# Patch embedding, rotary attention, and gated attention experts over images

A Trainium2 kernel in raw Bass, and a series of changes to it. Each change is traced through the code, then its result is given.

The kernel runs one program per engine and orders the programs only by counted semaphores. Pixels are embedded into `h`, then four rotary attention steps run, then a router computes gates, and eight experts of four attention steps each add their gated outputs to `h`. A step handles 16 images as eight pairs: the tensor engine forms Q, K and V in the two `proj` banks, products for the row maxima in `maxb`, scores in `scb` and weighted values in `valb`. The scalar engine prepares Q, copies V into `VP` and takes exponentials; the vector engine prepares K, reduces maxima, normalizes into `ON` and adds outputs; the Pool engine builds `maxdiag`. The sync engine loads weights and gates and regroups `ON` into `OT` by DMA.

## The inputs

The reference program's inputs, by name, type and shape:

~~~text
x: float32 [64, 3, 96, 96]
L0_tok_W: float32 [256, 768]
L0_tok_b: float32 [256]
L0_attn_w_qkv: float32 [256, 768]
L0_attn_w_out: float32 [256, 256]
L0_attn_b_out: float32 [256]
L0_ffn_rW1: float32 [128, 256]
L0_ffn_rb1: float32 [128]
L0_ffn_ln_g: float32 [128]
L0_ffn_ln_b: float32 [128]
L0_ffn_rW2: float32 [8, 128]
L0_ffn_rb2: float32 [8]
L0_ffn_qW: float32 [8, 256, 256]
L0_ffn_qb: float32 [8, 256]
L0_ffn_kW: float32 [8, 256, 256]
L0_ffn_kb: float32 [8, 256]
L0_ffn_vW: float32 [8, 256, 256]
L0_ffn_vb: float32 [8, 256]
L0_ffn_oW: float32 [8, 256, 256]
L0_ffn_ob: float32 [8, 256]
~~~

## The kernel

This version passes the check below. Parts that the changes do not touch are left out, as marked.

~~~python
from contextlib import ExitStack
import numpy as np
import concourse.bass as bass
from concourse import mybir
F32 = mybir.dt.float32
BF16 = mybir.dt.bfloat16
U32 = mybir.dt.uint32
ALU = mybir.AluOpType
ACT = mybir.ActivationFunctionType
AX = mybir.AxisListType.X
IMAGES, CHANNELS, SIDE, PATCH = 64, 3, 96, 16
GRID = SIDE // PATCH
T = GRID * GRID
D = 256
HEADS, HD = 16, 16
NE = 8
RH = 128
P = 128
KC = D // P
BATCH = 16
NB = IMAGES // BATCH
PAIRS = BATCH // 2
HALF = PAIRS * T
TOK = BATCH * T
HG, HH = 4, 4
HT = HH * T
SLOT = 64
PAD = SLOT - T
S2 = NB
FC = CHANNELS * PATCH * PATCH // P
RT = 96
NT = NB * TOK // RT
EPS = 1e-5
CONSTS = {}
# ... lines 35 to 39 left out
CW = _at
def constants():
    t = np.zeros((P, CW), np.float32)
    row = np.arange(P)
    def put(name, a):
        lo, hi = CONSTS[name]
        t[:, lo:hi] = a
# ... lines 47 to 60 left out
    put("iota", np.tile(np.arange(NE), NT)[None])
# ... lines 62 to 64 left out
def build(nc, pixels, tokW, tokB, wqkv1, wrot1, wout1, bout1, rW1, rvecs, rW2, rb2, wts, qkb, vb, oW, ob, table, out):
    with ExitStack() as ctx:
        def sb(name, shape, dt=F32):
            return ctx.enter_context(nc.sbuf_tensor(name, shape, dt))
        gate_dram = nc.dram_tensor("gate_dram", (NE, NB, 2, HALF), F32).ap()
        ct = sb("ct", [P, CW])
        def const(name, rows=P):
            lo, hi = CONSTS[name]
            return ct[0:rows, lo:hi]
# ... lines 74 to 96 left out
        QH = sb("QH", [P, 2, HG, PAIRS, HT])
        KP = sb("KP", [P, 2, HG, PAIRS, P])
        KH = sb("KH", [P, 2, HG, PAIRS, HT], BF16)
        QP = sb("QP", [P, 2, HG, PAIRS, P], BF16)
        Kb = sb("Kb", [P, HALF], BF16)
        VP = sb("VP", [P, PAIRS, HEADS, HD, 2])
# ... lines 103 to 108 left out
        ON = sb("ON", [P, HH, PAIRS, T])
        OT = sb("OT", [P, KC, TOK])
        rope_a, rope_b = sq[:, 0].rearrange("p (t n) -> p t n", t=2), sq[:, 1].rearrange("p (t n) -> p t n", t=2)
        rope_q, rope_k = std[:, 0], std[:, 1]
        def room(tile, t, n):
            return tile[:, t].rearrange("p g n t -> p (g n t)")[:, 0:n]
        xpix = [room(QH, t, FC * TOK).rearrange("p (c n) -> p c n", c=FC) for t in range(2)]
        oW_all = room(KP, 0, NE * KC * D).rearrange("p (e c n) -> p e c n", e=NE, c=KC)
        tokw = room(KP, 1, FC * D).rearrange("p (c n) -> p c n", c=FC)
        gatesT = room(QH, 0, NB * TOK)[0:NE]
        r = room(QH, 1, NB * TOK)
        rsq = room(QH, 1, 2 * NB * TOK)[:, NB * TOK:]
        KH_room = KH[0:RT, 1].rearrange("p g n t -> p (g n t)").bitcast(F32)
        _at = [0]
        def small(*shape, dt=F32):
            n = int(np.prod(shape))
            a = KH_room[:, _at[0]:_at[0] + n]
            _at[0] += n
            a = a.bitcast(U32) if dt == U32 else a
            return a if len(shape) == 1 else a.rearrange("p (a b) -> p a b", a=shape[0]) if len(shape) == 2 else \
                a.rearrange("p (a b c) -> p a b c", a=shape[0], b=shape[1])
        lg, rs = small(4, NT, NE), small(4, NT)
        top, topi, topf = small(NT, 8), small(NT, 8, dt=U32), small(NT, 8)
        gsel, gates = small(2, NT, NE), small(NT, NE)
        bank = [ctx.enter_context(nc.psum_tensor(f"bank{i}", [P, 512], F32)) for i in range(8)]
        proj, maxb, scb, valb = bank[0:2], bank[2:4], bank[4:6], bank[6:8]
        S = {n: ctx.enter_context(nc.semaphore(n)) for n in (
            "small_loaded oW_loaded rope_w_loaded cast_done zeroed bias_masked obcol_mm obcol_copied obias_tr obias_made "
            "x_loaded patch_done h_ready mean_done centered squared var_done std_ready rstd_ready normed "
            "bias_ready q_done q_free k_done k_free rope_part rope_q_ready rope_k_ready k_prep "
            "v_done v_free gate_loaded0 gate_loaded1 "
            "max_mm max_ready maxdiag_ready score_done exp_done pv_done rsum_ready scale_ready o_ready "
            "ot_loaded out_done out_added wqk_loaded wv_loaded wo_loaded "
            "r_done r_ready rmean_done rcentered rsquared rvar_done rstd_done rrstd r_normed r_relu logit_done gstep gexp "
            "gates_ready gtr_done gtr_copied gate_stored gobias_done gobias_added out_stored").split()}
        block = ctx.enter_context(nc.Block())
        NSMALL = 10
        half = lambda i: slice(i * HALF, (i + 1) * HALF)
        by_token = lambda a: a.rearrange("p (n t) -> p n t", t=T)
        def step(e, b):
            return S2 + e * NB + b
        @block.sync
        def _(sp):
            def load(dst, src, s):
                sp.dma_start(dst, src).then_inc(S[s], 16)
            load(tokw, tokW, "small_loaded")
            load(xpix[0], pixels[0], "x_loaded")
            for dst, src in ((ct[:], table), (tokb[:], tokB), (rvec[:], rvecs), (rw1[:], rW1), (rw2[:], rW2), (rb2_row[:], rb2),
                             (bias_all[:, :, 16:24], qkb), (vbT[:], vb), (ob_nat[:], ob)):
                load(dst, src, "small_loaded")
            sp.wait_ge(S["x_loaded"], 16)
            load(xpix[1], pixels[1], "x_loaded")
            load(oW_all, oW, "oW_loaded")
            load(wqk[:, 0], wqkv1[:, :, 0:D], "rope_w_loaded")
            load(wqk[:, 1], wqkv1[:, :, D:2 * D], "rope_w_loaded")
            load(wv[:], wqkv1[:, :, 2 * D:3 * D], "rope_w_loaded")
            load(wo[:], wout1, "rope_w_loaded")
            load(wrot[:], wrot1, "rope_w_loaded")
            load(bout[:], bout1, "rope_w_loaded")
            for b in range(2, NB):
                sp.wait_ge(S["x_loaded"], b * 16)
                sp.wait_ge(S["patch_done"], (b - 2) * 4 + 4)
                load(xpix[b % 2], pixels[b], "x_loaded")
            def regroup(s):
                sp.wait_ge(S["o_ready"], s * PAIRS + PAIRS)
                for i in range(2):
                    for x_ in range(2):
                        src = ON[i:i + 127:2].rearrange("p (c x) n t -> p x c (n t)", x=2)[:, x_]
                        load(OT[x_ * 64:(x_ + 1) * 64, :, half(i)], src, "ot_loaded")
            def load_gates(e, b):
                for i in range(2):
                    src = gate_dram[bass.ds(e, 1), b, i] if not isinstance(e, int) else gate_dram[e:e + 1, b, i]
                    load(gate_rep[i:i + 127:2, b % 2].rearrange("p n t -> p (n t)"), src.partition_broadcast(64).rearrange("q o n -> q (o n)"),
                         f"gate_loaded{b % 2}")
            def matrix(e, t):
                if isinstance(e, int):
                    return wts[e, :, t]
                return wts[bass.ds(e, 1)].rearrange("o p t c n -> p (o t) c n")[:, t]
            for b in range(NB):
                regroup(b)
            load(wqk[:, 0], matrix(0, 0), "wqk_loaded")
            load(wqk[:, 1], matrix(0, 1), "wqk_loaded")
            load(wv[:], matrix(0, 2), "wv_loaded")
            sp.wait_ge(S["out_done"], NB * 4)
            load(wo[:], matrix(0, 3), "wo_loaded")
            sp.wait_ge(S["gtr_copied"], NB * 2)
            load(gate_dram.rearrange("e b i n -> e (b i n)"), gatesT, "gate_stored")
            sp.wait_ge(S["gate_stored"], 16)
            load_gates(0, 0)
            def expert(e, last):
                for b in range(NB):
                    s = step(e, b)
                    if isinstance(e, int) and e == 0 and b == 0:
                        load_gates(e, 1)
                    else:
                        regroup(s - 1)
                        if b < NB - 1:
                            load_gates(e, b + 1)
                        elif not last:
                            load_gates(e + 1, 0)
                    if b == 0 and not (isinstance(e, int) and e == 0):
                        sp.wait_ge(S["out_done"], s * 4)
                        load(wo[:], matrix(e, 3), "wo_loaded")
                    if b == NB - 2 and not last:
                        sp.wait_ge(S["q_done"], (s + 1) * HG + HG)
                        sp.wait_ge(S["k_done"], (s + 1) * HG + HG)
                        load(wqk[:, 0], matrix(e + 1, 0), "wqk_loaded")
                        load(wqk[:, 1], matrix(e + 1, 1), "wqk_loaded")
                    if b == NB - 1 and not last:
                        sp.wait_ge(S["v_done"], s * PAIRS + PAIRS)
                        load(wv[:], matrix(e + 1, 2), "wv_loaded")
            expert(0, False)
# ... lines 221 to 224 left out
            for b in range(NB):
                sp.wait_ge(S["out_added"], step(NE - 1, b) * 4 + 4)
                load(out[b], h[:, b], "out_stored")
            sp.wait_ge(S["out_stored"], NB * 16)
        @block.tensor
        def _(pe):
            mm = nc.tensor.matmul
            ident = const("ident")
            def product(o, pairs):
                for k, (lhsT, rhs) in enumerate(pairs):
                    last = mm(o, lhsT, rhs, start=(k == 0), stop=(k == len(pairs) - 1))
                return last
            def patches(b):
                pe.wait_ge(S["x_loaded"], b * 16 + 16)
                for j in range(4):
                    i, m = j // 2, j % 2
                    if b:
                        pe.wait_ge(S["h_ready"], (b - 1) * 4 + j + 1)
                    product(bank[j][:, 0:HALF], [(tokw[:, c, m * P:(m + 1) * P], xpix[b % 2][:, c, half(i)]) for c in range(FC)])\
                        .then_inc(S["patch_done"], 1)
            def means(n, b):
                for i in range(2):
                    u = n * 8 + b * 2 + i
                    if n == 0:
                        pe.wait_ge(S["h_ready"], b * 4 + i * 2 + 2)
                    else:
                        pe.wait_ge(S["out_added"], b * 4 + 4)
                    if u >= 2:
                        pe.wait_ge(S["centered"], (u - 1) * 2)
                    product(bank[4 + i][:, 0:HALF], [(const("mean_d"), h[:, b, c, half(i)]) for c in range(KC)])\
                        .then_inc(S["mean_done"], 1)
            def variances(n, b):
                for i in range(2):
                    u = n * 8 + b * 2 + i
                    pe.wait_ge(S["squared"], u + 1)
                    if u >= 2:
                        pe.wait_ge(S["std_ready"], u - 1)
                    product(bank[6 + i][:, 0:HALF], [(const("mean_d"), sq[:, c, half(i)]) for c in range(KC)])\
                        .then_inc(S["var_done"], 1)
            def output_bias():
                pe.wait_ge(S["oW_loaded"], 16)
                for m in range(KC):
                    for e in range(NE):
                        last = product(bank[7][:, 400 + m * NE + e:401 + m * NE + e],
                                       [(oW_all[:, e, c, m * P:(m + 1) * P], vbT[:, c, e:e + 1]) for c in range(KC)])
                last.then_inc(S["obcol_mm"], 1)
                pe.wait_ge(S["obcol_copied"], 1)
                for m in range(KC):
                    last = nc.tensor.transpose(bank[7][0:NE, m * P:(m + 1) * P], obias_col[:, m, :], ident)
                last.then_inc(S["obias_tr"], 1)
                pe.wait_ge(S["obias_made"], 1)
# ... lines 276 to 278 left out
            for k in range(1, NB + 2):
# ... lines 280 to 283 left out
                if k >= 2:
                    variances(0, k - 2)
            def project_qk(s, b, g, rope, waits):
                if g == 0:
                    if rope:
                        pe.wait_ge(S["normed"], b * 4 + 4)
                        if b == 0:
                            pe.wait_ge(S["rope_w_loaded"], 6 * 16)
                    elif b == 0:
                        pe.wait_ge(S["wqk_loaded"], (s - S2) * (32 // NB) + 32)
                for t, (done, wait) in enumerate(zip(("q_done", "k_done"), waits)):
                    if wait:
                        pe.wait_ge(S[wait[0]], wait[1])
                    for w, o in ((wqk[:, t], proj[t]), (wrot[:, :, t * D:(t + 1) * D], maxb[t]))[:2 if rope else 1]:
                        for i in range(2):
                            last = product(o[i * 64:(i + 1) * 64, 0:HALF],
                                           [(w[:, c, g * 64:(g + 1) * 64], xn[:, b, c, half(i)]) for c in range(KC)])
                    last.then_inc(S[done], 1)
            def project_v(s, b, p, rope, wait):
                if wait:
                    pe.wait_ge(S[wait[0]], wait[1])
                if p == 0 and b == 0 and not rope:
                    pe.wait_ge(S["wv_loaded"], (s - S2) * (16 // NB) + 16)
                for i in range(2):
                    at = i * HALF + p * T
                    last = product(proj[p % 2][i * SLOT:i * SLOT + T, 0:D], [(xn[:, b, c, at:at + T], wv[:, c, :]) for c in range(KC)])
                last.then_inc(S["v_done"], 1)
            def project_out(s, b, j, wait, first):
                if j == 0:
                    pe.wait_ge(S["ot_loaded"], s * 64 + 64)
                    if b == 0 and not first:
                        pe.wait_ge(S["wo_loaded"], (s - S2) * (16 // NB) + 16)
                if wait:
                    pe.wait_ge(S[wait[0]], wait[1])
                m, i = j // 2, j % 2
                product(proj[j % 2][:, 0:HALF], [(wo[:, c, m * P:(m + 1) * P], OT[:, c, half(i)]) for c in range(KC)])\
                    .then_inc(S["out_done"], 1)
            def maxima(s, b, p):
                if p == 0:
                    pe.wait_ge(S["q_free"], s * HG + HG)
                    pe.wait_ge(S["k_prep"], s * HG + HG)
                    if isinstance(s, int) and s == 0:
                        pe.wait_ge(S["zeroed"], 6)
                for u in range(2):
                    if not (isinstance(s, int) and s == 0 and p == 0):
                        pe.wait_ge(S["max_ready"], s * 16 + 2 * p - 1 + u)
                    for k in range(2):
                        g = 2 * u + k
                        last = mm(maxb[u][:, k * HT:(k + 1) * HT], QP[:, b % 2, g, p, :], KH[:, b % 2, g, p, :], start=True, stop=True)
                    last.then_inc(S["max_mm"], 1)
            def scores(s, b, p):
                pe.wait_ge(S["maxdiag_ready"], s * PAIRS + p + 1)
                for u in range(2):
                    if not (isinstance(s, int) and s == 0 and p == 0):
                        pe.wait_ge(S["exp_done"], s * 16 + 2 * p - 1 + u)
                    for k in range(2):
                        g = 2 * u + k
                        o = scb[u][:, k * HT:(k + 1) * HT]
                        mm(o, KP[:, b % 2, g, p, :], QH[:, b % 2, g, p, :], start=True, stop=False)
                        last = mm(o, same_image[:], maxdiag[:, p % 4, g * HH:(g + 1) * HH, :].rearrange("p h t -> p (h t)"),
                                  start=False, stop=True)
                    last.then_inc(S["score_done"], 1)
            def values(s, p):
                pe.wait_ge(S["exp_done"], s * 16 + 2 * p + 2)
                pe.wait_ge(S["v_free"], s * PAIRS + p + 1)
                if not (isinstance(s, int) and s == 0 and p < 2):
                    pe.wait_ge(S["o_ready"], s * PAIRS + p - 1)
                o = valb[p % 2]
                for hh in range(HH):
                    for g in range(HG):
                        n = g * HH + hh
                        mm(o[g * 32:(g + 1) * 32, hh * T:(hh + 1) * T],
                           VP[:, p, n].rearrange("k d i -> k (d i)"), probs[:, p % 2, n, :], start=True, stop=True)
                for g in range(HG):
                    last = mm(o[g * 32:(g + 1) * 32, HT:2 * HT], const("ones_pair"),
                              probs[:, p % 2, g * HH:(g + 1) * HH, :].rearrange("p h t -> p (h t)"), start=True, stop=True)
                last.then_inc(S["pv_done"], 1)
            def attend(s, b, follows, nxt, rope, out_prev):
                n, nb = s + 1, nxt
                if not follows:
                    maxima(s, b, 0)
                    maxima(s, b, 1)
                for p in range(PAIRS):
                    if p + 2 < PAIRS:
                        maxima(s, b, p + 2)
                    elif nxt is not None and not rope:
                        maxima(n, nb, p + 2 - PAIRS)
                    scores(s, b, p)
                    if p:
                        values(s, p - 1)
                    elif follows:
                        values(s - 1, PAIRS - 1)
                    if p == 0:
                        project_v(s, b, 6, rope, ("v_free", s * PAIRS + 5))
                        project_v(s, b, 7, rope, ("v_free", s * PAIRS + 6))
                    outs = out_prev and p in (2, 3)
                    if nxt is not None and p < HG and not rope:
                        g = p
                        if g == 0:
                            waits = ("v_free", s * PAIRS + 7), ("v_free", s * PAIRS + 8)
                        elif g == 3 and out_prev:
                            waits = ("out_added", (s - 1) * 4 + 1), ("out_added", (s - 1) * 4 + 2)
                        else:
                            waits = ("q_free", n * HG + g), ("k_free", n * HG + g)
                        project_qk(n, nb, g, rope, waits)
                    if outs:
                        j = 2 * (p - 2)
                        if nxt is not None and not rope:
                            waits = ("q_free", n * HG + p + 1), ("k_free", n * HG + p + 1)
                        elif j == 0:
                            waits = ("v_free", s * PAIRS + 7), ("v_free", s * PAIRS + 8)
                        else:
                            waits = ("out_added", (s - 1) * 4 + 1), ("out_added", (s - 1) * 4 + 2)
                        project_out(s - 1, (b - 1) % NB, j, waits[0], rope)
                        project_out(s - 1, (b - 1) % NB, j + 1, waits[1], rope)
                    if nxt is not None and p >= 5 and not rope:
                        for q in (2 * (p - 5), 2 * (p - 5) + 1):
                            if q >= 2:
                                wait = ("v_free", n * PAIRS + q - 1)
                            elif out_prev:
                                wait = ("out_added", (s - 1) * 4 + 3 + q)
                            else:
                                wait = (("q_free", "k_free")[q], n * HG + HG)
                            project_v(n, nb, q, rope, wait)
            def project_all(s, b, rope, waits):
                for g in range(HG):
                    project_qk(s, b, g, rope, waits if g == 0 else (("q_free", s * HG + g), ("k_free", s * HG + g)))
                for p in range(6):
                    project_v(s, b, p, rope, (("q_free", "k_free")[p], s * HG + HG) if p < 2 else ("v_free", s * PAIRS + p - 1))
            for b in range(NB):
                waits = (("out_added", (b - 2) * 4 + 3), ("out_added", (b - 2) * 4 + 4)) if b >= 2 else \
                    (("v_free", 7), ("v_free", 8)) if b else (None, None)
                if b:
                    pe.wait_ge(S["max_ready"], b * 16)
                project_all(b, b, True, waits)
                attend(b, b, False, None, True, b > 0)
                values(b, PAIRS - 1)
            s = NB - 1
            for j in range(4):
                project_out(s, s, j, ("out_added", (s - 1) * 4 + 3 + j) if j < 2 else ("out_added", s * 4 + j - 1), True)
            pe.wait_ge(S["o_ready"], NB * PAIRS)
            for k in range(NB + 1):
# ... lines 426 to 435 left out
            for k in range(2 * NB + 2):
                if k < 2 * NB:
                    pe.wait_ge(S["r_ready"], k + 1)
                    if k >= 2:
                        pe.wait_ge(S["rcentered"], k - 1)
                    mm(bank[2 + k % 2][:, 0:HALF], const("mean_r"), r[:, half(k)], start=True, stop=True).then_inc(S["rmean_done"], 1)
                if k >= 2:
                    u = k - 2
                    pe.wait_ge(S["rsquared"], u + 1)
                    if u >= 2:
                        pe.wait_ge(S["rstd_done"], u - 1)
                    mm(bank[4 + u % 2][:, 0:HALF], const("mean_r"), rsq[:, half(u)], start=True, stop=True).then_inc(S["rvar_done"], 1)
            for t in range(NT):
                pe.wait_ge(S["r_relu"], t // 3 + 1)
                o = bank[0][0:RT, t * NE:(t + 1) * NE]
                mm(o, r[:, t * RT:(t + 1) * RT], rw2[:], start=True, stop=False)
                last = mm(o, const("ones", 1)[:, 0:RT], rb2_row[:], start=False, stop=True)
            last.then_inc(S["logit_done"], 1)
            pe.wait_ge(S["gates_ready"], 1)
# ... lines 455 to 460 left out
            for n in range(4 * NB):
                b, m, i = n // 4, n // 2 % 2, n % 2
                pe.wait_ge(S["gtr_copied"], 2 * b + i + 1)
                if n >= 4:
                    pe.wait_ge(S["gobias_added"], n - 3)
                mm(bank[4 + n % 4][:, 0:HALF], obias[:, m * P:(m + 1) * P], gatesT[:, half(2 * b + i)],
                   start=True, stop=True).then_inc(S["gobias_done"], 1)
            pe.wait_ge(S["gobias_added"], 4 * NB)
            pe.wait_ge(S["gate_stored"], 16)
            project_all(S2, 0, False, (("gtr_copied", 2 * NB), ("gtr_copied", 2 * NB)))
            def expert(e, first, last_one):
                for b in range(NB):
                    s = step(e, b)
                    nxt = (b + 1) % NB if not (last_one and b == NB - 1) else None
                    attend(s, b, not (first and b == 0), nxt, False, not (first and b == 0))
            expert(0, True, False)
            with pe.Fori(1, NE - 1) as e:
                expert(e, False, False)
            expert(NE - 1, False, True)
            s = step(NE - 1, NB - 1)
            values(s, PAIRS - 1)
            for j in range(4):
                project_out(s, NB - 1, j, ("out_added", (s - 1) * 4 + 3 + j) if j < 2 else ("out_added", s * 4 + j - 1), False)
        @block.scalar
        def _(act):
            act_f = nc.scalar.activation
            hmask = const("hmask")
            act.wait_ge(S["small_loaded"], NSMALL * 16)
            def squares(n, b):
                for i in range(2):
                    u = n * 8 + b * 2 + i
                    act.wait_ge(S["centered"], (u + 1) * 2)
                    if u >= 2:
                        act.wait_ge(S["var_done"], u - 1)
                    act_f(sq[:, :, half(i)], xn[:, b, :, half(i)], ACT.Square).then_inc(S["squared"], 1)
            def roots(n, b):
                for i in range(2):
                    u = n * 8 + b * 2 + i
                    act.wait_ge(S["var_done"], u + 1)
                    if u >= 2:
                        act.wait_ge(S["rstd_ready"], u - 1)
                    act_f(std[:, i], bank[6 + i][:, 0:HALF], ACT.Sqrt, bias=const("eps"), scale=1.0).then_inc(S["std_ready"], 1)
# ... lines 503 to 513 left out
            def prepare_q(s, b, g, rope):
                src = by_token(rope_q if rope else proj[0][:, 0:HALF])
                bias = bias_none if rope else bias_cur
                if rope:
                    act.wait_ge(S["rope_q_ready"], b * HG + g + 1)
                else:
                    act.wait_ge(S["q_done"], s * HG + g + 1)
                for hh in range(HH):
                    act_f(QH[:, b % 2, g, :, hh * T:(hh + 1) * T], src, ACT.Identity,
                          bias=bias[:, g * HH + hh:g * HH + hh + 1], scale=hmask[:, hh:hh + 1])
                for i in range(2):
                    lo, hi = i * 64, (i + 1) * 64
                    last = act_f(QP[lo:hi, b % 2, g, :, i * SLOT:i * SLOT + T], src[lo:hi], ACT.Identity,
                                 bias=bias[lo:hi, 16 + g:17 + g], scale=1.0)
                last.then_inc(S["q_free"], 1)
            def copy_v(s, p):
                act.wait_ge(S["v_done"], s * PAIRS + p + 1)
                for i in range(2):
                    rows_ = slice(i * SLOT, i * SLOT + T)
                    last = act_f(VP[rows_, p, :, :, i], proj[p % 2][rows_, 0:D].rearrange("k (n d) -> k n d", d=HD), ACT.Copy)
                last.then_inc(S["v_free"], 1)
            def exps(s, p):
                for u in range(2):
                    act.wait_ge(S["score_done"], s * 16 + 2 * p + u + 1)
                    if u == 0 and not (isinstance(s, int) and s == 0 and p < 2):
                        act.wait_ge(S["pv_done"], s * PAIRS + p - 1)
                    act_f(probs[:, p % 2, u * 8:(u + 1) * 8, :], scb[u][:, 0:2 * HT].rearrange("p (h t) -> p h t", t=T),
                          ACT.Exp, scale=HD ** -0.5).then_inc(S["exp_done"], 1)
            def attend(s, b, nxt):
                for p in range(PAIRS):
                    exps(s, p)
                    if p == 0:
                        copy_v(s, 6)
                        copy_v(s, 7)
                    if nxt is not None and p < HG:
                        if p == 0 and nxt == 0:
                            act.wait_ge(S["bias_ready"], (s + 1 - S2) // NB + 1 if isinstance(s, int) else bias_count[0])
                        prepare_q(s + 1, nxt, p, False)
                    if nxt is not None and p >= 5:
                        copy_v(s + 1, 2 * (p - 5))
                        copy_v(s + 1, 2 * (p - 5) + 1)
            bias_count = [None]
            act.wait_ge(S["zeroed"], 6)
            for b in range(NB):
                for g in range(HG):
                    prepare_q(b, b, g, True)
                for p in range(6):
                    copy_v(b, p)
                attend(b, b, None)
            for k in range(NB + 1):
                if k < NB:
                    squares(1, k)
                if k:
                    roots(1, k - 1)
            for u in range(2 * NB):
                act.wait_ge(S["r_done"], u + 1)
                act_f(r[:, half(u)], bank[u % 2][:, 0:HALF], ACT.Identity, bias=rvec[:, 0:1], scale=1.0).then_inc(S["r_ready"], 1)
            for k in range(2 * NB + 1):
                if k < 2 * NB:
# ... lines 573 to 576 left out
                    act.wait_ge(S["rvar_done"], u + 1)
                    if u >= 2:
                        act.wait_ge(S["rrstd"], u - 1)
                    act_f(std[:, u % 2], bank[4 + u % 2][:, 0:HALF], ACT.Sqrt, bias=const("eps"), scale=1.0).then_inc(S["rstd_done"], 1)
            for u in range(2 * NB):
                act.wait_ge(S["r_normed"], u + 1)
                act_f(r[:, half(u)], r[:, half(u)], ACT.Relu, bias=rvec[:, 2:3], scale=rvec[:, 1:2]).then_inc(S["r_relu"], 1)
            act.wait_ge(S["gstep"], 2)
            act_f(lg[:, 1], lg[:, 0], ACT.Exp).then_inc(S["gexp"], 1)
            act.wait_ge(S["bias_ready"], 1)
            for g in range(HG):
                prepare_q(S2, 0, g, False)
            for p in range(6):
                copy_v(S2, p)
            def expert(e, last_one):
                bias_count[0] = e + 2
                for b in range(NB):
                    attend(step(e, b), b, (b + 1) % NB if not (last_one and b == NB - 1) else None)
            expert(0, False)
            with act.Fori(1, NE - 1) as e:
                expert(e, False)
            expert(NE - 1, True)
        @block.vector
        def _(dve):
            v = nc.vector
            hmask = const("hmask")
            v.memset(bias_none[:], 0.0).then_inc(S["zeroed"], 1)
            dve.wait_ge(S["small_loaded"], NSMALL * 16)
            v.tensor_copy(same_image[:], const("same_image")).then_inc(S["cast_done"], 1)
            for g in range(HG):
                for hh in range(HH):
                    last = v.tensor_scalar(bias_all[:, :, g * HH + hh], bias_all[:, :, 16 + g], hmask[:, hh:hh + 1], None, ALU.mult)
            last.then_inc(S["bias_masked"], 1)
            dve.wait_ge(S["obcol_mm"], 1)
# ... lines 611 to 613 left out
            def center(n, b):
                for i in range(2):
                    dve.wait_ge(S["mean_done"], n * 8 + b * 2 + i + 1)
                    for c in range(KC):
                        v.tensor_tensor(xn[:, b, c, half(i)], h[:, b, c, half(i)], bank[4 + i][:, 0:HALF],
                                        ALU.subtract).then_inc(S["centered"], 1)
            def scale(n, b):
                for i in range(2):
                    u = n * 8 + b * 2 + i
                    dve.wait_ge(S["std_ready"], u + 1)
                    if u >= 2:
                        dve.wait_ge(S["normed"], (u - 1) * 2)
                    v.reciprocal(rstd[:, i], std[:, i]).then_inc(S["rstd_ready"], 1)
                    dve.wait_ge(S["rstd_ready"], u + 1)
                    for c in range(KC):
                        xs = xn[:, b, c, half(i)]
                        v.tensor_tensor(xs, xs, rstd[:, i], ALU.mult).then_inc(S["normed"], 1)
# ... lines 631 to 652 left out
            def prepare_k(s, b, g, rope):
                src = by_token(rope_k if rope else proj[1][:, 0:HALF])
                bias = bias_none if rope else bias_cur
                if rope:
                    rope_sum(s, b, g)
                else:
                    dve.wait_ge(S["k_done"], s * HG + g + 1)
                for i in range(2):
                    lo, hi = i * 64, (i + 1) * 64
                    v.tensor_scalar(KP[lo:hi, b % 2, g, :, i * SLOT:i * SLOT + T], src[lo:hi], bias[lo:hi, 20 + g:21 + g], None, ALU.add)
                if not (isinstance(s, int) and s == 0 and g == 0):
                    dve.wait_ge(S["k_prep"], s * HG + g)
                v.tensor_scalar(by_token(Kb[:]), src, bias[:, 20 + g:21 + g], None, ALU.add).then_inc(S["k_free"], 1)
                dve.wait_ge(S["k_free"], s * HG + g + 1)
                for hh in range(HH):
                    last = v.tensor_scalar(KH[:, b % 2, g, :, hh * T:(hh + 1) * T], by_token(Kb[:]), hmask[:, hh:hh + 1], None, ALU.mult)
                last.then_inc(S["k_prep"], 1)
            def add_out(s, b, j, bias):
                m, i = j // 2, j % 2
                dve.wait_ge(S["out_done"], s * 4 + j + 1)
                hs = h[:, b, m, half(i)]
                if bias is None:
                    last = v.tensor_tensor(hs, proj[j % 2][:, 0:HALF], hs, ALU.add)
                else:
                    last = v.scalar_tensor_tensor(out=hs, in0=proj[j % 2][:, 0:HALF], scalar=bias[:, m:m + 1], in1=hs,
                                                  op0=ALU.add, op1=ALU.add)
                last.then_inc(S["out_added"], 1)
            def reduce_max(s, p):
                if not (isinstance(s, int) and s == 0 and p < 4):
                    dve.wait_ge(S["maxdiag_ready"], s * PAIRS + p - 3)
                for u in range(2):
                    dve.wait_ge(S["max_mm"], s * 16 + 2 * p + u + 1)
                    v.tensor_reduce(rowmax[:, p % 4, u * 8:(u + 1) * 8], maxb[u][:, 0:2 * HT].rearrange("p (h t) -> p h t", t=T), AX,
                                    ALU.max).then_inc(S["max_ready"], 1)
            def normalize(s, b, p, gated):
                n = s * PAIRS + p
                dve.wait_ge(S["pv_done"], n + 1)
                if not (isinstance(s, int) and s == 0 and p < 2):
                    dve.wait_ge(S["o_ready"], n - 1)
                o = valb[p % 2]
                v.reciprocal(rsum[:, p % 2], o[:, HT:2 * HT].rearrange("p (h t) -> p h t", t=T)).then_inc(S["rsum_ready"], 1)
                if p == 0 and not (isinstance(s, int) and s == 0):
                    dve.wait_ge(S["ot_loaded"], s * 64)
                dve.wait_ge(S["rsum_ready"], n + 1)
                factor = rsum
                if gated:
                    if p == 0:
                        dve.wait_ge(S[f"gate_loaded{b % 2}"], (s - b - S2) * 16 + b // 2 * 32 + 32)
                    v.tensor_tensor(scale_o[:, p % 2], rsum[:, p % 2], gate_rep[:, b % 2, p:p + 1, :].to_broadcast([P, HH, T]),
                                    ALU.mult).then_inc(S["scale_ready"], 1)
                    dve.wait_ge(S["scale_ready"], n - S2 * PAIRS + 1)
                    factor = scale_o
                v.tensor_tensor(ON[:, :, p, :], o[:, 0:HT].rearrange("p (h t) -> p h t", t=T), factor[:, p % 2],
                                ALU.mult).then_inc(S["o_ready"], 1)
            def attend(s, b, follows, nxt, rope, out_prev):
                if not follows:
                    reduce_max(s, 0)
                    reduce_max(s, 1)
                for p in range(PAIRS):
                    if p + 2 < PAIRS:
                        reduce_max(s, p + 2)
                    elif nxt is not None:
                        reduce_max(s + 1, p + 2 - PAIRS)
                    if p:
                        normalize(s, b, p - 1, not rope)
                    elif follows:
                        normalize(s - 1, (b - 1) % NB, PAIRS - 1, not rope)
                    if nxt is not None and p < HG:
                        if p == 0 and nxt == 0:
                            dve.wait_ge(S["bias_ready"], bias_count[0])
                        prepare_k(s + 1, nxt, p, False)
                    if out_prev and p in (2, 3):
                        for j in (2 * (p - 2), 2 * (p - 2) + 1):
                            add_out(s - 1, (b - 1) % NB, j, bout if rope else None)
            bias_count = [None]
            dve.wait_ge(S["zeroed"], 6)
            for b in range(NB):
                for g in range(HG):
                    prepare_k(b, b, g, True)
                attend(b, b, False, None, True, b > 0)
                normalize(b, b, PAIRS - 1, False)
            for j in range(4):
                add_out(NB - 1, NB - 1, j, bout)
            for k in range(NB + 1):
                if k < NB:
                    center(1, k)
# ... lines 739 to 753 left out
            def then(ins):
                done[0] += 1
                ins.then_inc(S["gstep"], 1)
                dve.wait_ge(S["gstep"], done[0])
# ... lines 758 to 790 left out
            for g in range(HG):
                prepare_k(S2, 0, g, False)
            def expert(e, first, last_one):
                bias_count[0] = e + 2
                for b in range(NB):
                    nxt = (b + 1) % NB if not (last_one and b == NB - 1) else None
                    attend(step(e, b), b, not (first and b == 0), nxt, False, not (first and b == 0))
# ... lines 798 to 806 left out
        def _(pool):
# ... lines 808 to 812 left out
            pool.wait_ge(S["obcol_mm"], 1)
            g_.memset(KP[:, 0], 0.0).then_inc(S["zeroed"], 1)
            pool.wait_ge(S["patch_done"], 4 * NB)
            g_.memset(KP[:, 1], 0.0).then_inc(S["zeroed"], 1)
            def diagonal(s, p):
                pool.wait_ge(S["max_ready"], s * 16 + 2 * p + 2)
                if not (isinstance(s, int) and s == 0 and p < 4):
                    pool.wait_ge(S["score_done"], s * 16 + 2 * (p - 3))
                g_.tensor_tensor(maxdiag[:, p % 4], rowmax[:, p % 4].unsqueeze(2).to_broadcast([P, HEADS, T]),
                                 const("negdiag").unsqueeze(1).to_broadcast([P, HEADS, T]), ALU.mult).then_inc(S["maxdiag_ready"], 1)
            def load_bias(e):
                src = bias_all[:, e] if isinstance(e, int) else bias_all[:, bass.ds(e, 1), :].rearrange("p o n -> p (o n)")
                g_.tensor_copy(bias_cur[:], src).then_inc(S["bias_ready"], 1)
# ... lines 826 to 830 left out
            def expert(e, last_one):
                for b in range(NB):
                    s = step(e, b)
                    for p in range(PAIRS):
                        diagonal(s, p)
                        if b == NB - 2 and p == 6 and not last_one:
                            pool.wait_ge(S["q_free"], (s + 1) * HG + HG)
                            pool.wait_ge(S["k_free"], (s + 1) * HG + HG)
                            load_bias(e + 1)
# ... lines 840 to 843 left out
def rows(a, n=P):
    return a.reshape(-1, n, *a.shape[1:]).swapaxes(0, 1)
def kernel(x, L0_tok_W, L0_tok_b, L0_attn_w_qkv, L0_attn_w_out, L0_attn_b_out, L0_ffn_rW1, L0_ffn_rb1, L0_ffn_ln_g,
# ... lines 847 to 852 left out
    def heads_rows(w):
        return np.asarray(w).reshape(HG, 2, 2, HD, -1).transpose(2, 0, 3, 1, 4).reshape(P, KC, -1)
# ... lines 855 to 869 left out
    args = [nc.dram_tensor(f"in_{name}", a.shape, mybir.dt.from_np(a.dtype), kind="ExternalInput").ap()
            for name, a in arrays.items()]
    out = nc.dram_tensor("out_h", (NB, P, KC, TOK), F32, kind="ExternalOutput").ap()
# ... lines 873 to 876 left out
~~~

## The check

Each version is built for the chip and then run in the instruction-level simulator with its race detector on. The run must end, and the outputs must be finite and agree with the reference within bounds. A version can fail by a data race (a PSUM bank conflict among them), a semaphore race, a deadlock, NaN or inf, wrong values, a read of memory that it has not written, or a refusal by the build. The simulator fills memory that was never written with NaN and refuses most reads of bytes that still belong to an earlier tile.

## Change 1, to the kernel above

~~~diff
--- before.py
+++ after.py
@@ -557,7 +557,7 @@
             for b in range(NB):
                 for g in range(HG):
                     prepare_q(b, b, g, True)
-                for p in range(6):
+                for p in range(7):
                     copy_v(b, p)
                 attend(b, b, None)
             for k in range(NB + 1):
@@ -586,7 +586,7 @@
             act.wait_ge(S["bias_ready"], 1)
             for g in range(HG):
                 prepare_q(S2, 0, g, False)
-            for p in range(6):
+            for p in range(7):
                 copy_v(S2, p)
             def expert(e, last_one):
                 bias_count[0] = e + 2
~~~

The scalar engine's two opening loops, one per rope step and one at `S2`, now call `copy_v` for seven pairs instead of six, ahead of `attend`. Two things are to be checked: whether each `v_free` count the tensor engine waits for still stands for the copy that released that `proj` bank, and whether `v_done` for pair 6 can arrive before any `exps` of the step has run.

`copy_v` ends in `last.then_inc(S["v_free"], 1)`, and `attend` still calls `copy_v(s, 6)` and `copy_v(s, 7)` at `p == 0`. A rope step raises `v_free` nine times for eight pairs. After step 0 it stands at 9, so `project_v(1, 1, 2)`, which takes 9 for the copy of step 1's pair 0, may overwrite `proj[0]` before that copy.

`v_done` reaches 7 through `project_v(0, 0, 6)`, issued after `scores(0, 0, 0)`. There `scores` skips its `exp_done` wait, and `project_v` needs only `v_free` at 5, so the seventh early copy runs before any `exps`.

`exps(0, 0)` follows, then `copy_v(0, 6)` again. Its wait for 7 is already met, and the matmul behind that count has seen only `v_free` at 5, the copy of pair 4. Both calls write `VP[rows_, p, :, :, i]` with `p` 6, and issue order alone does not order them. This race lies in step 0, ahead of the miscount in step 1. On a chip this repeat rewrites equal values; the miscount would do the harm.

Verdict: it fails with a data race.

Result: the version failed with a data race.

~~~text
RaceCondition: Single-core race (core 0)
WRITE(VP) without proper synchronization with prior op WRITE(VP) which is Activation instruction #69, but this WRITE is only synchronized with Activation instructions through #66.
Prior Instruction I-8064 : ACT Activation wait:S[v_done]>=7 out=[dt.float32@VP_set+3072:[[4096, 36], [2, 256]]] in=[dt.float32@bank0_set:[[512, 36], [1, 256]], 0, 1, 0] func=ActivationFunctionType.Copy 
Current Instruction I-8071 : ACT Activation wait:S[v_done]>=7 out=[dt.float32@VP_set+3072:[[4096, 36], [2, 256]]] in=[dt.float32@bank0_set:[[512, 36], [1, 256]], 0, 1, 0] func=ActivationFunctionType.Copy 
~~~

## Change 2, to the kernel above

This one passes the check and is taken as given; a later change starts from it.

~~~diff
--- before.py
+++ after.py
@@ -358,8 +358,14 @@
                     last = mm(o[g * 32:(g + 1) * 32, HT:2 * HT], const("ones_pair"),
                               probs[:, p % 2, g * HH:(g + 1) * HH, :].rearrange("p h t -> p (h t)"), start=True, stop=True)
                 last.then_inc(S["pv_done"], 1)
-            def attend(s, b, follows, nxt, rope, out_prev):
+            def attend(s, b, follows, nxt, rope, out_prev, outs_before=False):
                 n, nb = s + 1, nxt
+                def outputs(j, *waits):
+                    if nxt is None:
+                        waits = (("v_free", s * PAIRS + 7), ("v_free", s * PAIRS + 8)) if j == 0 else \
+                            (("out_added", (s - 1) * 4 + 1), ("out_added", (s - 1) * 4 + 2))
+                    for k in range(2):
+                        project_out(s - 1, (b - 1) % NB, j + k, waits[k], rope)
                 if not follows:
                     maxima(s, b, 0)
                     maxima(s, b, 1)
~~~

## Change 3, to the kernel above

~~~diff
--- before.py
+++ after.py
@@ -136,7 +136,7 @@
             "small_loaded oW_loaded rope_w_loaded cast_done zeroed bias_masked obcol_mm obcol_copied obias_tr obias_made "
             "x_loaded patch_done h_ready mean_done centered squared var_done std_ready rstd_ready normed "
             "bias_ready q_done q_free k_done k_free rope_part rope_q_ready rope_k_ready k_prep "
-            "v_done v_free gate_loaded0 gate_loaded1 "
+            "v_done v_free gate_loaded "
             "max_mm max_ready maxdiag_ready score_done exp_done pv_done rsum_ready scale_ready o_ready "
             "ot_loaded out_done out_added wqk_loaded wv_loaded wo_loaded "
             "r_done r_ready rmean_done rcentered rsquared rvar_done rstd_done rrstd r_normed r_relu logit_done gstep gexp "
@@ -171,6 +171,8 @@
                 load(xpix[b % 2], pixels[b], "x_loaded")
             def regroup(s):
                 sp.wait_ge(S["o_ready"], s * PAIRS + PAIRS)
+                if not (isinstance(s, int) and s == 0):
+                    sp.wait_ge(S["out_done"], s * 4)
                 for i in range(2):
                     for x_ in range(2):
                         src = ON[i:i + 127:2].rearrange("p (c x) n t -> p x c (n t)", x=2)[:, x_]
@@ -179,7 +181,7 @@
                 for i in range(2):
                     src = gate_dram[bass.ds(e, 1), b, i] if not isinstance(e, int) else gate_dram[e:e + 1, b, i]
                     load(gate_rep[i:i + 127:2, b % 2].rearrange("p n t -> p (n t)"), src.partition_broadcast(64).rearrange("q o n -> q (o n)"),
-                         f"gate_loaded{b % 2}")
+                         "gate_loaded")
             def matrix(e, t):
                 if isinstance(e, int):
                     return wts[e, :, t]
@@ -697,7 +699,7 @@
                 factor = rsum
                 if gated:
                     if p == 0:
-                        dve.wait_ge(S[f"gate_loaded{b % 2}"], (s - b - S2) * 16 + b // 2 * 32 + 32)
+                        dve.wait_ge(S["gate_loaded"], (s - S2) * 32 + 32)
                     v.tensor_tensor(scale_o[:, p % 2], rsum[:, p % 2], gate_rep[:, b % 2, p:p + 1, :].to_broadcast([P, HH, T]),
                                     ALU.mult).then_inc(S["scale_ready"], 1)
                     dve.wait_ge(S["scale_ready"], n - S2 * PAIRS + 1)
~~~

The two gate semaphores become one, `gate_loaded`, counted 32 per step, and `regroup` also waits for `out_done` at `s * 4`. Two things are to be checked: whether `gate_loaded` at `(s - S2) * 32 + 32` implies that both `gate_rep` loads of step `s` have landed, and whether the tensor engine can reach that `out_done` count without the `regroup` that waits for it.

After its wait for `gate_stored`, the sync engine issues `load_gates(0, 0)`, and `expert(0, False)` opens with `load_gates(e, 1)`; no wait stands between them. Each call is two DMAs of 16, so four DMAs worth 64 are in flight on `gate_loaded`. `normalize` of step 4 waits for `(s - S2) * 32 + 32`, which is 32. The Trainium skill's DMA page states that a DMA's 16 comes from engines finishing independently, and that a later DMA's early increments can fill an earlier one's count. A sum of 32 may hold 24 from `b` 0 and 8 from `b` 1.

The added wait closes no circle. `out_done` at `s * 4` asks for the `project_out` calls of step `s - 1`, and those await `ot_loaded` at `s * 64`, which `regroup(s - 1)` supplies.

The vector engine can therefore pass at 32 while part of `gate_rep[:, 0]` has not landed. The `tensor_tensor` into `scale_o` then multiplies by bytes that the load has not written.

Verdict: it fails with a semaphore race.

Result: the version failed with a semaphore race.

~~~text
SemaphoreRace: DVE (I-11076) waits for semaphore $131 gate_loaded >= 32, which can be met by SP (I-109) (incremented it to 16), SP (I-110) (incremented it to 32) and also by SP (I-111) (incremented it to 48), SP (I-112) (incremented it to 64): on hardware the wait may pass after either.
~~~

## Change 4, to the kernel above

~~~diff
--- before.py
+++ after.py
@@ -336,12 +336,11 @@
                 for u in range(2):
                     if not (isinstance(s, int) and s == 0 and p == 0):
                         pe.wait_ge(S["exp_done"], s * 16 + 2 * p - 1 + u)
+                    mm(scb[u][:, 0:2 * HT], same_image[:], maxdiag[:, p % 4, u * 8:(u + 1) * 8, :].rearrange("p h t -> p (h t)"),
+                       start=True, stop=False)
                     for k in range(2):
                         g = 2 * u + k
-                        o = scb[u][:, k * HT:(k + 1) * HT]
-                        mm(o, KP[:, b % 2, g, p, :], QH[:, b % 2, g, p, :], start=True, stop=False)
-                        last = mm(o, same_image[:], maxdiag[:, p % 4, g * HH:(g + 1) * HH, :].rearrange("p h t -> p (h t)"),
-                                  start=False, stop=True)
+                        last = mm(scb[u][:, k * HT:(k + 1) * HT], KP[:, b % 2, g, p, :], QH[:, b % 2, g, p, :], start=False, stop=k == 1)
                     last.then_inc(S["score_done"], 1)
             def values(s, p):
                 pe.wait_ge(S["exp_done"], s * 16 + 2 * p + 2)
~~~

In `scores`, one matmul of `same_image` with eight heads of `maxdiag` now opens the accumulation, and the two `KP` by `QH` matmuls add to its halves. Two things are to be checked: whether both later matmuls accumulate onto columns of `scb[u]` that the opening one has written, and whether the `maxdiag` slice puts each head's term in the columns of that head's scores.

The opening `mm(scb[u][:, 0:2 * HT], ...)` has `start=True` and writes 288 fp32 columns of a 512-column bank on all 128 partitions. By the Trainium skill's PSUM page such a matmul clears the bank's written bits and sets those of its own columns; a matmul without the flag adds where a bit is set. The two `KP` matmuls have `start=False` and cover columns 0 to 143 and 144 to 287, so both accumulate. The two `u` use different banks, and except at the first pair of step 0, ahead of which no `exps` runs, the `exp_done` wait precedes each opening, so `exps` has finished with the bank.

`maxdiag[:, p % 4, u * 8:(u + 1) * 8, :]` flattened puts head `8u + 4k + hh` at column `(4k + hh) * 36 + t`. The `QH` product of group `g = 2 * u + k` puts that head at `k * 144 + hh * 36 + t`, the same column.

`score_done` rides on the `k == 1` matmul. Matmuls complete in program order, so it covers all three before `exps` reads the bank or `diagonal` refills the `maxdiag` slot.

Verdict: it passes the check.

Result: the version passed the check.

## Change 5, on top of change 2

~~~diff
--- before.py
+++ after.py
@@ -336,12 +336,11 @@
                 for u in range(2):
                     if not (isinstance(s, int) and s == 0 and p == 0):
                         pe.wait_ge(S["exp_done"], s * 16 + 2 * p - 1 + u)
+                    mm(scb[u][:, 0:2 * HT], same_image[:], maxdiag[:, p % 4, u * 8:(u + 1) * 8, :].rearrange("p h t -> p (h t)"),
+                       start=True, stop=False)
                     for k in range(2):
                         g = 2 * u + k
-                        o = scb[u][:, k * HT:(k + 1) * HT]
-                        mm(o, KP[:, b % 2, g, p, :], QH[:, b % 2, g, p, :], start=True, stop=False)
-                        last = mm(o, same_image[:], maxdiag[:, p % 4, g * HH:(g + 1) * HH, :].rearrange("p h t -> p (h t)"),
-                                  start=False, stop=True)
+                        last = mm(scb[u][:, k * HT:(k + 1) * HT], KP[:, b % 2, g, p, :], QH[:, b % 2, g, p, :], start=False, stop=k == 1)
                     last.then_inc(S["score_done"], 1)
             def values(s, p):
                 pe.wait_ge(S["exp_done"], s * 16 + 2 * p + 2)
@@ -414,7 +413,7 @@
             def project_all(s, b, rope, waits):
                 for g in range(HG):
                     project_qk(s, b, g, rope, waits if g == 0 else (("q_free", s * HG + g), ("k_free", s * HG + g)))
-                for p in range(6):
+                for p in range(7):
                     project_v(s, b, p, rope, (("q_free", "k_free")[p], s * HG + HG) if p < 2 else ("v_free", s * PAIRS + p - 1))
             for b in range(NB):
                 waits = (("out_added", (b - 2) * 4 + 3), ("out_added", (b - 2) * 4 + 4)) if b >= 2 else \
@@ -478,7 +477,7 @@
                 for b in range(NB):
                     s = step(e, b)
                     nxt = (b + 1) % NB if not (last_one and b == NB - 1) else None
-                    attend(s, b, not (first and b == 0), nxt, False, not (first and b == 0))
+                    attend(s, b, not (first and b == 0), nxt, False, not (first and b == 0), not (first and b < 2))
             expert(0, True, False)
             with pe.Fori(1, NE - 1) as e:
                 expert(e, False, False)
@@ -549,21 +548,20 @@
                 for p in range(PAIRS):
                     exps(s, p)
                     if p == 0:
-                        copy_v(s, 6)
                         copy_v(s, 7)
                     if nxt is not None and p < HG:
                         if p == 0 and nxt == 0:
                             act.wait_ge(S["bias_ready"], (s + 1 - S2) // NB + 1 if isinstance(s, int) else bias_count[0])
                         prepare_q(s + 1, nxt, p, False)
-                    if nxt is not None and p >= 5:
-                        copy_v(s + 1, 2 * (p - 5))
-                        copy_v(s + 1, 2 * (p - 5) + 1)
+                    if nxt is not None and p >= HG:
+                        for q in range(2 * (p - HG), min(2 * (p - HG) + 2, PAIRS - 1)):
+                            copy_v(s + 1, q)
             bias_count = [None]
             act.wait_ge(S["zeroed"], 6)
             for b in range(NB):
                 for g in range(HG):
                     prepare_q(b, b, g, True)
-                for p in range(6):
+                for p in range(7):
                     copy_v(b, p)
                 attend(b, b, None)
             for k in range(NB + 1):
@@ -592,7 +590,7 @@
             act.wait_ge(S["bias_ready"], 1)
             for g in range(HG):
                 prepare_q(S2, 0, g, False)
-            for p in range(6):
+            for p in range(7):
                 copy_v(S2, p)
             def expert(e, last_one):
                 bias_count[0] = e + 2
@@ -711,6 +709,9 @@
                 v.tensor_tensor(ON[:, :, p, :], o[:, 0:HT].rearrange("p (h t) -> p h t", t=T), factor[:, p % 2],
                                 ALU.mult).then_inc(S["o_ready"], 1)
             def attend(s, b, follows, nxt, rope, out_prev):
+                def outputs(j):
+                    for k in range(2):
+                        add_out(s - 1, (b - 1) % NB, j + k, bout if rope else None)
                 if not follows:
                     reduce_max(s, 0)
                     reduce_max(s, 1)
@@ -719,6 +720,8 @@
                         reduce_max(s, p + 2)
                     elif nxt is not None:
                         reduce_max(s + 1, p + 2 - PAIRS)
+                    if out_prev and p == 7:
+                        outputs(2)
                     if p:
                         normalize(s, b, p - 1, not rope)
                     elif follows:
@@ -727,9 +730,8 @@
                         if p == 0 and nxt == 0:
                             dve.wait_ge(S["bias_ready"], bias_count[0])
                         prepare_k(s + 1, nxt, p, False)
-                    if out_prev and p in (2, 3):
-                        for j in (2 * (p - 2), 2 * (p - 2) + 1):
-                            add_out(s - 1, (b - 1) % NB, j, bout if rope else None)
+                    if out_prev and p == 5:
+                        outputs(0)
             bias_count = [None]
             dve.wait_ge(S["zeroed"], 6)
             for b in range(NB):
~~~

The score accumulation opens with the mask matmul, seven value pairs are projected and copied ahead of `attend`, `copy_v` starts at `p >= HG`, and `add_out` moves to `p` 5 and 7. Two things are to be checked: whether `project_v` and `copy_v` run once each per pair, keeping `v_done` and `v_free` aligned, and whether the tensor engine's `out_added` waits can be met by the moved `add_out` calls.

`project_all` now projects pairs 0 to 6, and the tensor engine's `attend` still issues `project_v(s, b, 6, rope, ("v_free", s * PAIRS + 5))` and pair 7. That is nine `v_done` increments against eight `copy_v` calls in a rope step. In step 0 the first projection of pair 6 fills `proj[0]`, raises `v_done` to 7, and `copy_v(0, 6)` reads bank 0. The second projection waits again for `v_free` at 5, the copy of pair 4. The waits of `maxima` and `scores` between them name no later copy, so its matmul may write bank 0 during that read. The Trainium skill's PSUM page lists this pairing as a collision that corrupts the read.

The `out_added` waits fail too. In step 1, `project_out` with `j` 2 at `p == 3` waits for 1. The first `add_out` now stands at the vector engine's `p == 5`, behind `reduce_max(1, 7)`, whose `maxima(1, 1, 7)` the tensor engine issues only at `p == 5`. That deadlock needs `out_prev`, which is false in step 0, so the bank conflict comes first.

Verdict: it fails with a data race.

Result: the version failed with a data race.

~~~text
PsumBankConflict: PSUM bank conflict (core 0): PE WRITE(bank0) and the earlier Activation READ(bank0) both use PSUM bank 0, partitions 0-31, and nothing orders them: the earlier instruction is Activation instruction #69 and engine PE is only synchronized with Activation instructions through #66. Two engines may not access one 2048-byte PSUM bank within the same 32-partition quadrant at the same time, reads included and whether or not their bytes overlap (here partitions 0-35 on Activation and 0-35 on PE): the bank is one single-ported RAM per partition and the hardware does not arbitrate. On trn2 the NEFF runs to completion and NRT reports TRAINIUM_NC_ERROR_TYPE_PSUM_COLLISION (NRT_EXEC_COMPLETED_WITH_ERR, code 1004), a colliding read can return corrupted data and a colliding Activation or DVE write is mostly dropped; measured for every pairing of a PE write, an Activation read or write and a DVE read or write in one block, clean across quadrants and across banks. Order the two with a semaphore wait, or put them on different banks. (neuron-cc's scheduler fences such pairs, in a pass concourse does not run; Tile serializes the accesses to each PSUM bank.)
[cut]
~~~

## Change 6, to the kernel above

~~~diff
--- before.py
+++ after.py
@@ -136,7 +136,7 @@
             "small_loaded oW_loaded rope_w_loaded cast_done zeroed bias_masked obcol_mm obcol_copied obias_tr obias_made "
             "x_loaded patch_done h_ready mean_done centered squared var_done std_ready rstd_ready normed "
             "bias_ready q_done q_free k_done k_free rope_part rope_q_ready rope_k_ready k_prep "
-            "v_done v_free gate_loaded0 gate_loaded1 "
+            "v_done v_free gate_loaded "
             "max_mm max_ready maxdiag_ready score_done exp_done pv_done rsum_ready scale_ready o_ready "
             "ot_loaded out_done out_added wqk_loaded wv_loaded wo_loaded "
             "r_done r_ready rmean_done rcentered rsquared rvar_done rstd_done rrstd r_normed r_relu logit_done gstep gexp "
@@ -179,7 +179,7 @@
                 for i in range(2):
                     src = gate_dram[bass.ds(e, 1), b, i] if not isinstance(e, int) else gate_dram[e:e + 1, b, i]
                     load(gate_rep[i:i + 127:2, b % 2].rearrange("p n t -> p (n t)"), src.partition_broadcast(64).rearrange("q o n -> q (o n)"),
-                         f"gate_loaded{b % 2}")
+                         "gate_loaded")
             def matrix(e, t):
                 if isinstance(e, int):
                     return wts[e, :, t]
@@ -697,7 +697,7 @@
                 factor = rsum
                 if gated:
                     if p == 0:
-                        dve.wait_ge(S[f"gate_loaded{b % 2}"], (s - b - S2) * 16 + b // 2 * 32 + 32)
+                        dve.wait_ge(S["gate_loaded"], (s - S2) * 32 + 32)
                     v.tensor_tensor(scale_o[:, p % 2], rsum[:, p % 2], gate_rep[:, b % 2, p:p + 1, :].to_broadcast([P, HH, T]),
                                     ALU.mult).then_inc(S["scale_ready"], 1)
                     dve.wait_ge(S["scale_ready"], n - S2 * PAIRS + 1)
~~~

The semaphores `gate_loaded0` and `gate_loaded1` are replaced by one, `gate_loaded`, which `normalize` awaits at 32 per gated step. Two things are to be checked: whether each slot of `gate_rep` has been read by `normalize` before `load_gates` refills it, and whether `gate_loaded` at `(s - S2) * 32 + 32` can be reached only when both loads of step `s` have landed.

`load_gates(e, b + 1)` fills slot `(b + 1) % 2`, last read in step `s - 1`. Past the opening call it is issued after `regroup(s - 1)`, which waits for `o_ready` at `(s - 1) * PAIRS + PAIRS`. Each `normalize` waits for `scale_ready`, raised by the instruction that reads `gate_rep`, before its `o_ready` instruction. All eight reads of the slot are therefore over when it is refilled, and this place holds.

`load_gates(0, 0)` and the `load_gates(e, 1)` that opens `expert(0, False)` follow each other on the sync engine with no wait between. They are four DMAs of 16 on the one `gate_loaded`, 64 in all, and they fill both slots. Step 4 waits for `(4 - 4) * 32 + 32`, which is 32. The Trainium skill's DMA page says that each DMA's engines finish independently and that a later DMA's increments can complete an earlier one's count. Thus 20 increments from the `b` 0 loads and 12 from the `b` 1 loads also make 32. The vector engine can then read `gate_rep[:, 0]` before step 4's gates have landed.

Verdict: it fails with a semaphore race.

Result: the version failed with a semaphore race.

~~~text
SemaphoreRace: DVE (I-11055) waits for semaphore $131 gate_loaded >= 32, which can be met by SP (I-106) (incremented it to 16), SP (I-107) (incremented it to 32) and also by SP (I-108) (incremented it to 48), SP (I-109) (incremented it to 64): on hardware the wait may pass after either.
~~~

## Change 7, to the kernel above

~~~diff
--- before.py
+++ after.py
@@ -549,9 +549,9 @@
                         if p == 0 and nxt == 0:
                             act.wait_ge(S["bias_ready"], (s + 1 - S2) // NB + 1 if isinstance(s, int) else bias_count[0])
                         prepare_q(s + 1, nxt, p, False)
-                    if nxt is not None and p >= 5:
-                        copy_v(s + 1, 2 * (p - 5))
-                        copy_v(s + 1, 2 * (p - 5) + 1)
+                    if nxt is not None and p >= HG:
+                        for q in range(2 * (p - HG), min(2 * (p - HG) + 2, PAIRS - 1)):
+                            copy_v(s + 1, q)
             bias_count = [None]
             act.wait_ge(S["zeroed"], 6)
             for b in range(NB):
~~~

In the scalar engine's `attend`, the `copy_v` calls for the next step now start at `p >= HG`, at most two per iteration, and cover pairs 0 to 6. Two things are to be checked: whether each `v_done` that these calls await can be raised without a later `exps`, and whether `v_free` rises once per pair, so that its waiters overwrite `proj` only after the copy they mean.

At `p` 4 to 7 the new range gives pairs 0 and 1, 2 and 3, 4 and 5, then 6. In step 4, `copy_v(5, 0)` awaits `v_done` 41, raised after `scores(4, 0, 5)`, which needs `exp_done` 73 and 74 from `exps(4, 4)`, already issued; pairs 1 to 5 follow the same way. Pair 6 awaits 47 from `project_v(5, 1, 6)`, behind `scores(5, 1, 0)`, whose waits are 79 and 80 from `exps(4, 7)`, also issued. No later `exps` is needed.

At `p == 0` of step 5 the scalar engine still calls `copy_v(s, 6)`, so `v_free` rises nine times for eight pairs. Both calls write `VP[rows_, p, :, :, i]` with `p` 6. The second finds `v_done` at 47 already met, and the matmul behind that count had seen only `exp_done` 80 and `v_free` 45, both ahead of the first copy. Nothing orders the two `VP` writes. The first copy's `v_free` 47 also admits `project_qk(6, 2, 0)` to `proj[0]`, so on a chip the repeat can copy queries into `VP`.

Verdict: it fails with a data race.

Result: the version failed with a data race.

~~~text
RaceCondition: Single-core race (core 0)
WRITE(VP) without proper synchronization with prior op WRITE(VP) which is Activation instruction #398, but this WRITE is only synchronized with Activation instructions through #397.
Prior Instruction I-8643 : ACT Activation wait:S[v_done]>=47 out=[dt.float32@VP_set+3072:[[4096, 36], [2, 256]]] in=[dt.float32@bank0_set:[[512, 36], [1, 256]], 0, 1, 0] func=ActivationFunctionType.Copy 
Current Instruction I-8651 : ACT Activation wait:S[v_done]>=47 out=[dt.float32@VP_set+3072:[[4096, 36], [2, 256]]] in=[dt.float32@bank0_set:[[512, 36], [1, 256]], 0, 1, 0] func=ActivationFunctionType.Copy 
~~~
